# A change to a kernel

A Trainium2 kernel in Tile. Each change is traced through the code before it is run; then its result is given, and at the end why.

## The inputs

The reference program's inputs, by name, type and shape:

~~~text
x: float32 [32, 128, 56, 56]
L0_conv_dw_weight: float32 [4, 128, 128]
L0_conv_dw_bias: float32 [4, 128]
L0_conv_fc1_w: float32 [33, 128]
L0_conv_fc1_b: float32 [33]
L0_conv_fc2_w: float32 [4, 33]
L0_conv_fc2_b: float32 [4]
L0_conv_ds_weight: float32 [128, 1, 3, 3]
L0_conv_ds_bias: float32 [128]
L1_conv_coeffs: float32 [10]
L2_conv_Wq: float32 [512, 64]
L2_conv_bq: float32 [512]
L2_conv_Wk: float32 [512, 64]
L2_conv_bk: float32 [512]
L2_conv_Wv: float32 [128, 128]
L2_conv_bv: float32 [128]
L2_conv_Wp: float32 [128, 1, 3, 3]
L2_conv_bp: float32 [128]
L3_conv_norm_w: float32 [128]
L3_conv_norm_b: float32 [128]
L3_conv_in_proj_w: float32 [512, 128]
L3_conv_conv_w: float32 [256, 4]
L3_conv_conv_b: float32 [256]
L3_conv_x_proj_w: float32 [40, 256]
L3_conv_dt_proj_w: float32 [256, 8]
L3_conv_dt_proj_b: float32 [256]
L3_conv_A_log: float32 [256, 16]
L3_conv_D: float32 [256]
L3_conv_out_proj_w: float32 [128, 256]
~~~

## The kernel

This version passes the check below. Parts that the changes do not touch are left out, as marked.

~~~python
from contextlib import ExitStack, contextmanager
from functools import partial
import numpy as np
import concourse.bass as bass
import concourse.tile as tile
from concourse import mybir
from concourse.bass import ds
from concourse.masks import make_identity
from concourse._compat import with_exitstack
F32 = mybir.dt.float32
F32R = mybir.dt.float32r
AF = mybir.ActivationFunctionType
ALU = mybir.AluOpType
AX = mybir.AxisListType
P = 128
H = W = 56
L = H * W
ROWS = 8
CH = ROWS * W
NCH = L // CH
HALO = 5
PW = W + 2 * HALO
UNROLL = 6
PREP = 17.5
PACE = (1.3, 0.8, 1.0, 1.0, 1.0, 0.0, 1.6)
REST = 92
G = 32
NG = P // G
BIAS = 3 * G
KEXP = 4
HID = 33
TEMP = 34.0
DILATIONS = (1, 3, 5)
NSPL = 10
NKNOT = 14
GMIN, GMAX = -2.0, 2.0
KNOTS = ((2, 4, 6, 8), (10, 12, 1, 3), (5, 7, 9, 11))
SUMS = ((0, 0), (0, 1), (1, 1), (1, 2), (2, 0), (2, 1), (2, 2))
HEADS = 8
GRID = 8
P2 = GRID * GRID
D2 = L // HEADS
ATT_EPS = 1e-7
DI = 2
NST = 16
DTR = 8
LOW = 32
B_ROW, C_ROW = 0, 64
DT_ROWS = (16, 24)
DCONV = 4
Q = 64
NB = DI * P // Q
NPAIR = NST // 2
STEPS = NPAIR * DI
AHEAD = 2
LAG = 3
FIRST, SECOND = 8, 4
READY = 12
GN_EPS = 1e-5
LN_EPS = 1e-5
# ... lines 61 to 63 left out
    def __init__(self, engine, step, ahead):
        self.engine, self.step, self.ahead = engine, step, ahead
        self.calls, self.reads, self.writes = [], [], []
        self.cost = self.bytes = self.ready = self.due = self.load = 0.0
        self.table = None
        self.next, self.fresh = [], []
class Plan:
    HOP = {"tensor": 0.24, "vector": 0.17, "scalar": 0.13, "gpsimd": 0.1, "sync": 0.2}
    STEP = 4.5
    WINDOW = 12
    RATE, LANDING = 2e5, 1.8
    TABLE = 1.28
    NEVER = 1e18
    GATE, BUSY = 3.413, 1.27
    PATIENCE = {"tensor": 0, "scalar": 0, "gpsimd": 0, "vector": 0, "sync": 0.0}
    def __init__(self, nc, tc):
        self.nc, self.tc = nc, tc
        self.works = None
        self.tiles, self.pitch = {}, {}
        self.step, self.ahead = 0, 0
        self.group = None
        for engine in ("tensor", "vector", "scalar", "gpsimd", "sync"):
            setattr(self, engine, Engine(self, engine))
    def start(self, ahead=0):
        self.works = []
        self.at(0, ahead)
    def at(self, step, ahead=0):
        self.step, self.ahead = step, ahead
    @contextmanager
    def together(self, share=1):
        self.group = Work(None, self.step, self.ahead)
        yield
        w, self.group = self.group, None
        if self.works is not None:
            w.cost = w.cost / share + 0.1 * (share > 1)
            self.works.append(w)
# ... lines 100 to 104 left out
        w.engine = engine
# ... lines 106 to 112 left out
    def region(self, ap):
        name = ap.tensor.name
        dims = ap.ap
        if ap.space == bass.MemoryType.DRAM and name not in self.pitch:
            return None
        pitch = self.pitch.get(name, dims[0][0])
        r0, c0 = divmod(ap.offset, pitch)
        r1, c1 = r0, c0
# ... lines 121 to 126 left out
    def price(self, w, engine, method, args, kw):
# ... lines 128 to 136 left out
        elif engine == "scalar":
            if method == "activation" and args[2] in (AF.Exp, AF.Tanh, AF.Ln):
                w.table = "ln" if args[2] == AF.Ln else "exp"
            columns = sum(isinstance(kw.get(k), bass.AP) for k in ("bias", "scale"))
            w.cost += 0.06 + 8.34e-4 * n + 0.09 * columns + 0.03 * (args[1].space != bass.MemoryType.PSUM)
        elif engine == "gpsimd":
# ... lines 143 to 153 left out
    def link(self):
        seen, uses, born = {}, {}, {}
        for i, w in enumerate(self.works):
            before = set()
            for writing, regions in ((False, w.reads), (True, w.writes)):
                for r in regions:
                    if r is None:
# ... lines 161 to 199 left out
    def attempt(self, born, behind):
        works = self.works
        waits = [0] * len(works)
        for i, w in enumerate(works):
            w.ready = 0.0
            for k in w.next + behind.get(i, []):
                waits[k] += 1
        left = dict(self.uses)
# ... lines 208 to 210 left out
        for name, (pool, tag, bufs) in self.tiles.items():
            slots[pool, tag] = [0.0] * bufs
            held[pool, tag] = []
        done = [False] * len(works)
        for i, w in enumerate(works):
            if not waits[i]:
                ready[w.engine].append(i)
        out = []
        while len(out) < len(works):
# ... lines 220 to 259 left out
            for name in self.used[i]:
                left[name] -= 1
                if not left[name]:
                    t = self.tiles[name][:2]
                    slots[t].append(end + self.HOP[e])
                    held[t].remove(name)
            for k in w.next + behind.get(i, []):
                v = works[k]
                waits[k] -= 1
# ... lines 269 to 273 left out
    def run(self, at, w, loads):
        left = w.cost
        while left > 0.0:
            k = int(at / self.GATE)
            speed = 1.0 if loads.get(k - 1, 0.0) >= self.BUSY else 0.5
            stay = min((k + 1) * self.GATE + 1e-9 - at, left / speed)
            loads[k] = loads.get(k, 0.0) + stay * speed * w.load / w.cost
            at, left = at + stay, left - stay * speed
        return at
    def issue(self):
        order, works = self.order(), self.works
        self.works = None
        with self.tc.manual_schedule():
            for i in order:
                for call in works[i].calls:
                    call()
class Engine:
    def __init__(self, plan, name):
        self.plan, self.name = plan, name
    def __getattr__(self, method):
        return lambda *args, **kw: self.plan.add(self.name, method, args, kw)
class Rotation:
    def __init__(self, plan, pool, name, bufs):
        self.plan, self.pool, self.name, self.bufs = plan, pool, name, bufs
    def tile(self, shape, dtype, tag, name, bufs=None):
        kw = {} if bufs is None else {"bufs": bufs}
        t = self.pool.tile(shape, dtype, tag=tag, name=name, **kw)
        self.plan.tiles[t.tensor.name] = (self.name, tag, bufs or self.bufs)
        return t
@with_exitstack
def tile_conv_stack(ctx: ExitStack, tc: tile.TileContext, out: bass.AP, x: bass.AP, w: dict):
    nc = tc.nc
    B = x.shape[0]
    plan = Plan(nc, tc)
    def pool(name, bufs, **kw):
        return Rotation(plan, ctx.enter_context(tc.tile_pool(name=name, bufs=bufs, **kw)), name, bufs)
    const = ctx.enter_context(tc.tile_pool(name="const", bufs=1))
    small = pool("small", 2)
# ... lines 312 to 316 left out
    dramp = ctx.enter_context(tc.tile_pool(name="dramp", bufs=1, space=bass.MemoryType.DRAM))
# ... lines 318 to 321 left out
    def load(name, shape, src=None):
        t = const.tile(list(shape), F32, tag=name, name=name)
        nc.sync.dma_start(t[:], w[name] if src is None else src)
        return t
    def setup(cols, dtype=F32, name="setup"):
        return wide.tile([P, cols], dtype, tag="wide", name=name)
# ... lines 328 to 333 left out
    fc2b = load("fc2b", [P, KEXP], w["fc2b"].to_broadcast([P, KEXP]))
    wqT = load("wqT", [P2 + 1, HEADS * P2])
    wkT = load("wkT", [P2 + 1, HEADS * P2])
    wv = load("wv", [P, P])
    normw = load("normw", [P, 1])
# ... lines 339 to 345 left out
    ident = const.tile([P, P], F32, name="ident")
    make_identity(nc, ident[:])
    jmat = const.tile([P, P], F32, name="jmat")
    nc.vector.memset(jmat[:], 1.0 / P)
    ids = const.tile([P, G], F32, name="ids")
# ... lines 351 to 353 left out
    sums = const.tile([P, Q], F32, name="sums")
    nc.vector.tensor_add(sums[:], ident[:, 0:Q], ident[:, Q : 2 * Q])
    ones4 = const.tile([P, NST], F32, name="ones4")
# ... lines 357 to 359 left out
    sel = const.tile([P, NST, Q], F32R, name="sel")
    nc.vector.tensor_copy(sel[:], ones4[:].unsqueeze(2).to_broadcast([P, NST, Q]))
    low = load("low", [P, 2])
    dtT = const.tile([P, DI * P], F32R, name="dtTr")
    dtw = setup(DI * P, name="t")
    nc.sync.dma_start(dtw[:], w["dtT"])
    nc.vector.tensor_copy(dtT[:], dtw[:])
    nc.vector.scalar_tensor_tensor(dtT[:], dtT[:], low[:, 1:2], dtw[:], ALU.mult, ALU.add)
    def column(name, value):
        t = const.tile([P, 1], F32, name=name)
        nc.vector.memset(t[:], value)
        return t
    mhalf = column("mhalf", -0.5)
    one = column("one", 1.0)
    lneps = column("lneps", LN_EPS)
    tiny = column("tiny", 1e-30)
    def stacked(name, scale, bias):
        taps = const.tile([P, NG * 3], F32, name=f"{name}s")
        nc.sync.dma_start(taps[:], w[name])
        t = const.tile([P, NG, 3, G], F32, name=f"{name}T")
        for c in range(NG):
            for i in range(3):
                nc.vector.tensor_scalar(
                    t[:, c, i, :], ids[:], taps[:, 3 * c + i : 3 * c + i + 1], scale, ALU.mult, ALU.mult
                )
        if bias:
            brow = setup(P, name="g")
            nc.sync.dma_start(brow[BIAS : BIAS + 1, :], w[f"{name}b"])
            nc.vector.tensor_scalar_mul(
                t[BIAS : BIAS + 1, :, 0, :], brow[BIAS : BIAS + 1, :].rearrange("p (c j) -> p c j", c=NG), scale
            )
        return t
    dsT = stacked("ds", 0.5, True)
    wpT = stacked("wp", 1.0, False)
    wpb = load("wpb", [P, 1])
    ddiag = const.tile([P, DI, P], F32, name="ddiag")
    for db in range(DI):
        nc.vector.tensor_scalar_mul(ddiag[:, db, :], ident[:], dvec[:, db : db + 1])
    NM = NKNOT - 2
    cpad = const.tile([P, NSPL + 4], F32, name="cpad")
    nc.vector.memset(cpad[:], 0.0)
    nc.sync.dma_start(cpad[:, 2 : 2 + NSPL], w["coeffs"].to_broadcast([P, NSPL]))
    pc = small.tile([P, NM], F32, tag="pc", name="pc", bufs=1)
# ... lines 403 to 407 left out
    pa = small.tile([P, NM], F32, tag="pa", name="pa", bufs=1)
    py_ = small.tile([P, NM], F32, tag="py", name="py", bufs=1)
    p2 = small.tile([P, NM], F32, tag="p2", name="p2", bufs=1)
    p3 = small.tile([P, NM], F32, tag="p3", name="p3", bufs=1)
    nc.scalar.activation(pa[:], pc[:], AF.Abs)
    nc.scalar.activation(py_[:], pa[:], AF.Ln, bias=tiny[:, 0:1])
    nc.scalar.activation(py_[:], py_[:], AF.Exp, scale=1.0 / 3.0)
    for _ in range(3):
        nc.vector.tensor_mul(p2[:], py_[:], py_[:])
        nc.vector.tensor_mul(p3[:], p2[:], py_[:])
        nc.vector.tensor_sub(p3[:], p3[:], pa[:])
        nc.vector.tensor_scalar(p2[:], p2[:], 3.0, 1e-30, ALU.mult, ALU.add)
        nc.vector.reciprocal(p2[:], p2[:])
# ... lines 421 to 425 left out
    kneg = const.tile([P, len(KNOTS)], F32, name="kneg")
    wspl = const.tile([P, len(SUMS), G], F32, name="wspl")
    cs = small.tile([P, len(SUMS)], F32, tag="csum", name="csum", bufs=1)
    nc.vector.memset(cs[:], 0.0)
    for s, knots in enumerate(KNOTS):
        for k, m in enumerate(knots):
            rows = slice(G * k, G * k + G)
            nc.vector.memset(kneg[rows, s : s + 1], -GMIN - m * (GMAX - GMIN) / (NKNOT - 1))
            for i, (f, s1) in enumerate(SUMS):
# ... lines 435 to 438 left out
    bv1 = const.tile([P, 2], F32, name="bv1")
    nc.vector.memset(bv1[:], 1.0)
    nc.sync.dma_start(bv1[:, 0:1], w["bv"])
    winT = const.tile([P, DCONV, DI * P], F32, name="winT")
    nc.sync.dma_start(winT[:], w["convwT"].to_broadcast([P, DCONV * DI * P]).rearrange("p (k e) -> p k e", k=DCONV))
# ... lines 444 to 448 left out
    cbT = const.tile([P, DI * P], F32R, name="cbT")
# ... lines 450 to 456 left out
    onesr = const.tile([P, 1], F32R, name="onesr")
# ... lines 458 to 460 left out
    xts = [const.tile([P, L], F32, name=f"xt{k}") for k in range(3)]
    sts = [const.tile([P, NCH, 6], F32, name=f"st{k}") for k in range(2)]
    xns = [const.tile([P, CH + DCONV - 1], F32, name=f"xn{k}") for k in range(3)]
    dbls = [const.tile([P, CH], F32R, name=f"dbl{k}") for k in range(2)]
    xcs = [const.tile([P, DI, CH], F32, name=f"xc{k}") for k in range(2)]
    halves = [[const.tile([P, 2, CH], F32, name=f"{n}{k}") for k in range(2 * DI)] for n in ("delta", "du")]
    sz = const.tile([P, DI, CH], F32, name="sz")
    delta = const.tile([P, DI, CH], F32, name="delta")
    du = const.tile([P, DI, CH], F32, name="du")
    padded = [dramp.tile([P, PW * PW], F32, name=f"padded{k}") for k in range(2)]
    onesd = dramp.tile([1, NG * ROWS * PW], F32, name="onesd")
    zero = setup(HALO * PW, name="t")
    nc.vector.memset(zero[:], 0.0)
    for pd in padded:
        nc.sync.dma_start(pd[:, 0 : HALO * PW], zero[:])
        nc.sync.dma_start(pd[:, (HALO + H) * PW :], zero[:])
    ones = setup(NG * ROWS * PW // 48, name="g")
    nc.vector.memset(ones[:], 1.0)
    nc.sync.dma_start(onesd[:].rearrange("a (p f) -> (a p) f", p=48), ones[:48, :])
    ycs = [const.tile([P, ROWS, PW], F32, name=f"yc{k}") for k in range(2)]
    for yc in ycs:
        nc.vector.memset(yc[:], 0.0)
    plan.pitch = {pd[:].tensor.name: PW * PW for pd in padded} | {onesd[:].tensor.name: NG * ROWS * PW}
    nc = plan
    def psum(cols=CH, rows=P):
        t = ps_mm.tile([P, 512], F32, tag="mm", name="mm")
        return t[:rows, :cols]
    class Stats:
        def __init__(self, xt, st=None):
            self.xt, self.done = xt, 0
            self.st = small.tile([P, NCH, 6], F32, tag="st", name="st") if st is None else st
        def take(self, upto):
            while self.done < upto:
                j = self.done
                nc.vector.bn_stats(self.st[:, j, :], self.xt[:, j * CH : (j + 1) * CH])
                self.done += 1
    def group_stats(st):
        mv = small.tile([P, 2], F32, tag="mv", name="mv")
        nc.vector.bn_aggr(mv[:], st[:].rearrange("p a b -> p (a b)"))
        pm = psum(1)
        nc.tensor.matmul(pm, gmat[:], mv[:, 0:1], start=True, stop=True)
        mg = small.tile([P, 1], F32, tag="mg", name="mg")
        nc.vector.tensor_copy(mg[:], pm)
        dm = small.tile([P, 1], F32, tag="dm", name="dm")
        nc.vector.tensor_sub(dm[:], mv[:, 0:1], mg[:])
        vv = small.tile([P, 1], F32, tag="vv", name="vv")
        nc.vector.scalar_tensor_tensor(vv[:], dm[:], dm[:, 0:1], mv[:, 1:2], ALU.mult, ALU.add)
        pv = psum(1)
        nc.tensor.matmul(pv, gmat[:], vv[:], start=True, stop=True)
        ve = small.tile([P, 1], F32, tag="ve", name="ve")
        nc.vector.tensor_scalar_add(ve[:], pv, GN_EPS)
        rs = small.tile([P, 1], F32, tag="rs", name="rs")
        nc.gpsimd.tensor_tensor(rs[:], ve[:], mhalf[:], ALU.pow)
        return mg, rs, ve, dm
    def silu(dst, ps):
        t = tmp.tile([P, CH], F32, tag="v", name="t")
        nc.scalar.activation(t[:], ps, AF.Tanh)
        nc.vector.scalar_tensor_tensor(dst, t[:], 1.0, ps, ALU.add, ALU.mult)
    turn = [0]
    def store_rows(pd, r0, rows, write):
        yc = ycs[turn[0] % 2]
        turn[0] += 1
        write(yc[:, 0:rows, HALO : HALO + W])
        o = (HALO + r0) * PW
        nc.sync.dma_start(pd[:, o : o + rows * PW], yc[:, 0:rows, :].rearrange("p r c -> p (r c)"))
    def load_stack(pd, j, dil, bias):
        t = stk.tile([P, NG, ROWS * PW], F32, tag="stack", name="stack")
        with plan.together():
            for k in range(3):
                o = (HALO + j * ROWS + (k - 1) * dil) * PW
                nc.sync.dma_start(
                    t[G * k : G * k + G], pd[:, o : o + ROWS * PW].rearrange("(c p) f -> p c f", c=NG)
                )
            if bias:
                nc.sync.dma_start(t[BIAS : BIAS + 1], onesd[:].rearrange("a (c f) -> a c f", c=NG))
        return t
    def depthwise(t, dil, weights, bias):
        ps = psum()
        for i in range(3):
            rows = BIAS + 1 if bias and i == 0 else BIAS
            o = HALO + (i - 1) * dil
            with plan.together(NG):
                for c in range(NG):
                    nc.tensor.matmul(
                        ps[G * c : G * c + G, :].rearrange("p (r c) -> p r c", c=W),
                        weights[:rows, c, i, :],
                        t[:rows, c, :].rearrange("p (r c) -> p r c", c=PW)[:, :, o : o + W],
                        start=(i == 0),
                        stop=(i == 2),
                        tile_position=(0, G * c),
                    )
        return ps
    def dynamic_conv(xt, st):
        first = Stats(xt)
        for j in range(NCH):
            first.take(j + 1)
            yield 1.0
        mg, rs, _, dm = group_stats(first.st)
        yield 3.0
        pooled = small.tile([P, 1], F32, tag="pooled", name="pooled")
        nc.vector.tensor_mul(pooled[:], dm[:], rs[:])
        ph = psum(1, HID)
        nc.tensor.matmul(ph, fc1T[:], pooled[:], start=True, stop=True)
        hid = small.tile([HID, 1], F32, tag="hid", name="hid")
        nc.vector.tensor_scalar(hid[:], ph, fc1b[:, 0:1], 0.0, ALU.add, ALU.max)
        pl = psum(KEXP)
        nc.tensor.matmul(pl, hid[:].to_broadcast([HID, P]), fc2T[:], start=True, stop=True)
        att = small.tile([P, KEXP], F32, tag="att", name="att")
        nc.vector.tensor_add(att[:], pl, fc2b[:])
        mx = small.tile([P, 1], F32, tag="mx", name="mx")
# ... lines 571 to 576 left out
        attr = small.tile([P, KEXP], F32, tag="attr", name="attr")
        nc.vector.tensor_scalar_mul(attr[:], att[:], rs[:, 0:1])
        aggT = small.tile([P, P], F32, tag="aggT", name="aggT", bufs=1)
# ... lines 580 to 582 left out
        prod = small.tile([P, KEXP], F32, tag="attb", name="attb")
        nc.vector.tensor_mul(prod[:], att[:], dwb[:])
        aggb = small.tile([P, 1], F32, tag="aggb", name="aggb")
        nc.vector.tensor_reduce(aggb[:], prod[:], AX.X, ALU.add)
        pm = psum(1)
        nc.tensor.matmul(pm, aggT[:], mg[:], start=True, stop=True)
        nc.vector.tensor_sub(aggb[:], aggb[:], pm)
        yield 6.0
        pd = padded[0]
        def aggregate(j):
            ps = psum()
            nc.tensor.matmul(ps, aggT[:], xt[:, j * CH : (j + 1) * CH], start=True, stop=True)
            def write(dst):
                nc.scalar.activation(
                    dst, ps.rearrange("p (r c) -> p r c", c=W), AF.Identity, bias=aggb[:, 0:1]
                )
            store_rows(pd, j * ROWS, ROWS, write)
        for j in range(3):
            aggregate(j)
            yield 1.0
        steps = [(j, dil) for j in range(NCH) for dil in DILATIONS]
        stacks = [load_stack(pd, *steps[0], True)]
        yield 2.0
        after = Stats(xt, st)
        for i, (j, dil) in enumerate(steps):
            if dil == DILATIONS[0] and j + 3 < NCH:
                aggregate(j + 3)
                yield 1.0
            if i + 1 < len(steps):
                stacks.append(load_stack(pd, *steps[i + 1], True))
            ps = depthwise(stacks[i], dil, dsT, True)
            cols = slice(j * CH, (j + 1) * CH)
            g = tmp.tile([P, CH], F32, tag="v", name="g")
            silu(g[:], ps)
# ... lines 617 to 619 left out
            yield 3.0
        after.take(NCH)
        yield 2.0
    def spline(xt, st):
        mg, rs, ve, _ = group_stats(st)
        ab = small.tile([P, 3], F32, tag="ab", name="ab")
        kpu = (NKNOT - 1) / (GMAX - GMIN)
        nc.vector.tensor_scalar_mul(ab[:, 0:1], rs[:], -kpu)
        nc.vector.tensor_mul(ab[:, 1:2], ve[:], rs[:])
        nc.vector.tensor_scalar_mul(ab[:, 2:3], mg[:], -1.0)
        top = small.tile([P, 1], F32, tag="top", name="top")
        nc.scalar.activation(top[:], ab[:, 1:2], AF.Identity, bias=mg[:, 0:1], scale=GMAX)
        pab = psum(3 * NG)
        for c in range(NG):
            for k in range(4):
                nc.tensor.matmul(
                    pab[G * k : G * k + G, 3 * c : 3 * c + 3],
                    ident[:, G * c : G * c + G],
                    ab[:],
                    start=True,
                    stop=True,
                    tile_position=(0, G * k),
                )
        pab = pab.rearrange("p (c t) -> p c t", t=3)
        scl = small.tile([P, NG], F32, tag="scl", name="scl")
        nc.vector.tensor_copy(scl[:].unsqueeze(2), pab[:, :, 0:1])
        bia = small.tile([P, NG, 3], F32, tag="bia", name="bia")
        nc.vector.tensor_mul(
            bia[:], kneg[:].unsqueeze(1).to_broadcast([P, NG, 3]), pab[:, :, 1:2].to_broadcast([P, NG, 3])
        )
        nc.vector.tensor_add(bia[:], bia[:], pab[:, :, 2:3].to_broadcast([P, NG, 3]))
        def load_u(j):
            t = stk.tile([P, NG, ROWS * PW], F32, tag="stack", name="stack")
            with plan.together():
                for k in range(4):
                    for c in range(NG):
                        nc.sync.dma_start(
                            t[G * k : G * k + G, c, 0:CH], xt[G * c : G * c + G, j * CH : (j + 1) * CH]
                        )
            return t
        us = [load_u(0)]
        after = Stats(xt)
        yield 6.0
        for j in range(NCH):
            if j + 1 < NCH:
                us.append(load_u(j + 1))
            u = us[j]
            xs = xt[:, j * CH : (j + 1) * CH]
            hats = wide.tile([P, NG, 3, CH], F32, tag="wide", name="hats")
            for c in range(NG):
                for s in range(3):
                    nc.scalar.activation(
                        hats[:, c, s, :], u[:, c, 0:CH], AF.Abs, bias=bia[:, c, s : s + 1]
                    )
                nc.scalar.activation(hats[:, c], hats[:, c], AF.Relu, bias=one[:, 0:1], scale=scl[:, c : c + 1])
                yield 3.6
            ind = tmp.tile([P, CH], F32, tag="v", name="ind")
            nc.gpsimd.tensor_scalar(ind[:], xs, top[:, 0:1], clast, ALU.is_ge, ALU.mult)
            def combined(f):
                ps = psum()
                mine = [i for i, (f1, _) in enumerate(SUMS) if f1 == f]
                for i in mine:
                    with plan.together(NG):
                        for c in range(NG):
                            nc.tensor.matmul(
                                ps[G * c : G * c + G, :],
                                wspl[:, i, :],
                                hats[:, c, SUMS[i][1], :],
                                start=(i == mine[0]),
                                stop=(i == mine[-1]),
                                tile_position=(0, G * c),
                            )
                return ps
            ps = combined(2)
            nc.vector.tensor_add(xs, xs, ps)
            nc.gpsimd.tensor_add(xs, xs, ind[:])
            after.take(j)
            yield 2.2
            for f in range(2):
                ps = combined(f)
                sq = tmp.tile([P, CH], F32, tag="v", name="sq")
                nc.scalar.activation(sq[:], ps, AF.Square)
                cube = tmp.tile([P, CH], F32, tag="v", name="cube")
                nc.vector.tensor_mul(cube[:], sq[:], ps)
                nc.gpsimd.tensor_add(xs, xs, cube[:])
                yield 1.7
        after.take(NCH)
        return after.st
    def linear_attention(xt, st):
        mg, rs, _, _ = group_stats(st)
        nm = small.tile([P, 2], F32, tag="nm", name="nm")
        nc.vector.memset(nm[:], 0.0)
        nc.vector.tensor_scalar_mul(nm[:, 0:1], mg[:], -1.0)
        mcell = small.tile([P, 1], F32, tag="mcell", name="mcell")
        nc.vector.tensor_scalar_mul(mcell[:], mg[:], float(L) / P2)
        yield 3.0
        ws = wide.tile([P, NG, 3, CH], F32, tag="wide", name="ws")
        ws = ws[:].rearrange("p a b c -> p (a b c)")
        at = [0]
        def piece(cols, rows=P):
            at[0] += cols
            return ws[:rows, at[0] - cols : at[0]]
        s1 = piece(H * GRID)
        nc.vector.tensor_reduce(s1, xt[:].rearrange("p (a b) -> p a b", b=W // GRID), AX.X, ALU.add)
        s2 = piece(P2)
        nc.vector.tensor_reduce(
            s2.rearrange("p (a b) -> p a b", a=GRID),
            s1.rearrange("p (a r b) -> p a b r", a=GRID, b=GRID),
            AX.X,
            ALU.add,
        )
        nc.vector.tensor_scalar(s2, s2, mcell[:, 0:1], rs[:, 0:1], ALU.subtract, ALU.mult)
        pt = psum(P, P2)
        nc.tensor.transpose(pt, s2, ident[:])
        poolT = piece(P, P2 + 1)
        nc.scalar.activation(poolT[:P2, :], pt, AF.Copy, scale=float(P2) / L)
        nc.vector.memset(poolT[P2 : P2 + 1, :], 1.0)
        yield 6.0
        pk = psum(HEADS * P2)
        nc.tensor.matmul(pk, poolT, wkT[:], start=True, stop=True)
        k = piece(HEADS * P2)
        nc.scalar.activation(k, pk, AF.Relu)
        qT = piece(HEADS * P, P2)
        for g in range(2):
            pq = psum(4 * P, P2)
            for i in range(4):
                h = 4 * g + i
                nc.tensor.matmul(
                    pq[:, i * P : (i + 1) * P], wqT[:, h * P2 : (h + 1) * P2], poolT, start=True, stop=True
                )
            nc.scalar.activation(qT[:, 4 * g * P : 4 * (g + 1) * P], pq, AF.Relu)
        yield 4.0
        pw = psum(HEADS * P2)
        nc.tensor.matmul(pw, wv[:], k, start=True, stop=True)
        wk = piece(HEADS * P2)
        nc.vector.tensor_scalar_mul(wk, pw, rs[:, 0:1])
        pb = psum(2 * HEADS, P2)
        with plan.together():
            for h in range(HEADS):
                hp = slice(h * P2, (h + 1) * P2)
                nc.tensor.matmul(pb[:, 2 * h : 2 * h + 2], k[:, hp], bv1[:], start=True, stop=False)
                nc.tensor.matmul(pb[:, 2 * h : 2 * h + 2], wk[:, hp], nm[:], start=False, stop=True)
        kb = small.tile([P2, 2 * HEADS], F32, tag="kb", name="kb")
        nc.vector.tensor_copy(kb[:], pb)
        pd = psum(HEADS)
        for h in range(HEADS):
            nc.tensor.matmul(
                pd[:, h : h + 1], qT[:, h * P : (h + 1) * P], kb[:, 2 * h + 1 : 2 * h + 2], start=True, stop=True
            )
        rden = small.tile([P, HEADS], F32, tag="rden", name="rden")
        nc.vector.tensor_scalar_add(rden[:], pd, ATT_EPS)
        nc.vector.reciprocal(rden[:], rden[:])
        yield 6.0
        img = padded[1]
        kxs = [piece(D2, P2) for _ in range(2)]
        after = Stats(xt)
        stacks = []
        def head(h):
            px = psum(D2, P2)
            nc.tensor.matmul(
                px, wk[:, h * P2 : (h + 1) * P2], xt[:, h * D2 : (h + 1) * D2], start=True, stop=True
            )
            kx = kxs[h % 2]
            nc.scalar.activation(kx, px, AF.Identity, bias=kb[:, 2 * h : 2 * h + 1])
            pa = psum(D2)
            nc.tensor.matmul(pa, qT[:, h * P : (h + 1) * P], kx, start=True, stop=True)
            def write(dst):
                nc.scalar.activation(
                    dst, pa.rearrange("p (r c) -> p r c", c=W), AF.Copy, scale=rden[:, h : h + 1]
                )
            store_rows(img, h * (D2 // W), D2 // W, write)
        def conv(j):
            if j + 1 < NCH:
                stacks.append(load_stack(img, j + 1, 1, False))
            cols = slice(j * CH, (j + 1) * CH)
            ps = depthwise(stacks[j], 1, wpT, False)
            nc.vector.scalar_tensor_tensor(xt[:, cols], ps, wpb[:, 0:1], xt[:, cols], ALU.add, ALU.add)
            after.take(j + 1)
        for h in range(HEADS):
            head(h)
            yield 2.0
            if h == 2:
                stacks.append(load_stack(img, 0, 1, False))
            if h >= 3:
                conv(h - 3)
                yield 3.0
        for j in range(HEADS - 3, NCH):
            conv(j)
            yield 3.0
        return after.st
    def norm_weights(st, ctr, cb):
        mg, rs, _, _ = group_stats(st)
        nc.vector.tensor_scalar(ctr[:], ident[:], 1.0 / P, rs[:, 0:1], ALU.subtract, ALU.mult)
        pm = psum(1)
        nc.tensor.matmul(pm, ctr[:], mg[:], start=True, stop=True)
        nc.vector.tensor_scalar_mul(cb[:], pm, -1.0)
    def layer_norm(xt, xn, j, norm, before=None, other=None):
        if norm is None:
            nc.scalar.activation(other, other, AF.Ln, bias=one[:, 0:1])
            return
        ctr, cb = norm
        pm = psum()
        nc.tensor.matmul(pm, ctr[:], xt[:, j * CH : (j + 1) * CH], start=True, stop=True)
        sq = tmp.tile([P, CH], F32, tag="v", name="sq")
        nc.scalar.activation(sq[:], pm, AF.Square, bias=cb[:, 0:1])
        cen = tmp.tile([P, CH], F32, tag="v", name="cen")
        nc.scalar.activation(cen[:], pm, AF.Identity, bias=cb[:, 0:1])
        pv = psum()
        nc.tensor.matmul(pv, jmat[:], sq[:], start=True, stop=True)
        rstd = tmp.tile([P, CH], F32, tag="v", name="rstd")
        with plan.together():
            nc.scalar.activation(rstd[:], pv, AF.Ln, bias=lneps[:, 0:1])
            if other is not None:
                nc.scalar.activation(other, other, AF.Ln, bias=one[:, 0:1])
        nc.scalar.activation(rstd[:], rstd[:], AF.Exp, scale=-0.5)
        nc.gpsimd.tensor_mul(rstd[:], cen[:], rstd[:])
        if before is None:
            nc.gpsimd.memset(xn[:, : DCONV - 1], 0.0)
        else:
            nc.gpsimd.tensor_copy(xn[:, : DCONV - 1], before[:, CH:])
        nc.gpsimd.tensor_scalar(xn[:, DCONV - 1 :], rstd[:], normw[:, 0:1], normb[:, 0:1], ALU.mult, ALU.add)
    def gate(xn):
        for db in range(DI):
            ps = psum()
            nc.tensor.matmul(
                ps, wzT[:, db * P : (db + 1) * P], xn[:, DCONV - 1 :], start=True, stop=True
            )
            silu(sz[:, db, :], ps)
            yield 0.8
    def ssm_inputs(xt, k, norm):
        dbl, xc = dbls[k % 2], xcs[k % 2]
        j, xn = k % NCH, xns[k % 3]
        for db in range(DI):
            ch = slice(db * P, (db + 1) * P)
            ps = psum()
            for i in range(DCONV):
                nc.tensor.matmul(ps, winT[:, i, ch], xn[:, i : i + CH], start=(i == 0), stop=False)
            nc.tensor.matmul(ps, cbT[:, ch], onesr[:].to_broadcast([P, CH]), start=False, stop=True)
            silu(xc[:, db, :], ps)
            yield 3.3
        ps = psum()
        for db in range(DI):
            nc.tensor.matmul(ps, xprojT[:, db, :], xc[:, db, :], start=(db == 0), stop=(db == DI - 1))
        nc.scalar.copy(dbl[:], ps)
        nc.vector.scalar_tensor_tensor(dbl[:], dbl[:], low[:, 0:1], ps, ALU.mult, ALU.add)
        yield 1.7
        for db in range(DI):
            ps = psum()
            nc.tensor.matmul(ps, dtT[:, db * P : (db + 1) * P], dbl[:], start=True, stop=True)
            nc.scalar.activation(du[:, db, :], ps, AF.Abs, bias=dtb[:, db : db + 1])
            nc.vector.tensor_scalar(delta[:, db, :], ps, dtb[:, db : db + 1], 0.0, ALU.add, ALU.max)
            yield 0.8
        nc.scalar.activation(du[:], du[:], AF.Exp, scale=-1.0)
        layer_norm(xt, xns[(k + 1) % 3], j + 1, norm if j + 1 < NCH else None, xn, du[:])
        nc.gpsimd.tensor_add(delta[:], delta[:], du[:])
        nc.gpsimd.tensor_mul(du[:], delta[:], xc[:])
        yield 4.0
        for db in range(DI):
            for src, dst in zip((delta, du), halves):
                dst = dst[DI * (k % 2) + db]
                for s in range(2):
                    for r in range(2):
                        nc.sync.dma_start(dst[Q * s : Q * s + Q, r, :], src[Q * r : Q * r + Q, db, :])
        yield 1.0
    class Scan:
        def __init__(self, xt, dst, last, k):
            self.xt, self.dst, self.last, self.j, self.k = xt, dst, last, k % NCH, k
            self.dbl, self.xc = dbls[k % 2], xcs[k % 2]
            self.cbs, self.pbs, self.das, self.hcs, self.pys = {}, {}, {}, {}, {}
        def half(self, n):
            return (h[DI * (self.k % 2) + n % DI] for h in halves)
        def both(self, ps, row, p):
            rows = slice(row, row + 2 * LOW)
            pair = sel[rows, 2 * p : 2 * p + 2, :].rearrange("p a b -> p (a b)")
            nc.tensor.matmul(ps, pair, self.dbl[rows, :], start=True, stop=True)
        def c_rows(self, n):
            p, db = divmod(n, DI)
            if db == 0:
                ps = psum()
                self.both(ps, C_ROW, p)
                self.cbs[p] = cbp.tile([P, CH], F32, tag="cb", name="cb")
                nc.scalar.copy(self.cbs[p][:], ps)
        def b_rows(self, n):
            p, db = divmod(n, DI)
            if db == 0:
                self.pbs[p] = ps_bc.tile([P, 512], F32, tag="bc", name="pb")[:, :CH]
                self.both(self.pbs[p], B_ROW, p)
        def decay(self, n):
            p, db = divmod(n, DI)
            delta, _ = self.half(n)
            self.das[n] = [ps_da.tile([P, 512], F32, tag="da", name="da")[:, :CH] for i in range(2)]
            for i in range(2):
                b = 2 * db + i
                nc.scalar.activation(self.das[n][i], delta[:, i, :], AF.Exp, scale=amat[:, b, p : p + 1])
        def state(self, n):
            _, du = self.half(n)
            da = self.das.pop(n)
            h = ssm.tile([P, 2, CH], F32, tag="h", name="h", bufs=3)
            nc.vector.tensor_mul(h[:], du[:], self.pbs[n // DI].unsqueeze(1).to_broadcast([P, 2, CH]))
            for i in range(2):
                nc.vector.tensor_tensor_scan(
                    h[:, i, :],
                    da[i],
                    h[:, i, :],
                    0.0 if self.j == 0 else self.last[:, n, i : i + 1],
                    ALU.mult,
                    ALU.add,
                )
            self.h = h
        def products(self, n):
            h = self.h
            if self.j < NCH - 1:
                nc.scalar.copy(self.last[:, n, :], h[:, :, CH - 1])
            hc = ssm.tile([P, 2, CH], F32, tag="hc", name="hc", bufs=2)
            nc.gpsimd.tensor_mul(hc[:], h[:], self.cbs[n // DI][:].unsqueeze(1).to_broadcast([P, 2, CH]))
            self.hcs[n] = hc
        def add(self, n):
            p, db = divmod(n, DI)
            if p == 0:
                self.pys[db] = ps_y.tile([P, 512], F32, tag="y", name="y")[:, :CH]
                nc.tensor.matmul(self.pys[db], ddiag[:, db, :], self.xc[:, db, :], start=True, stop=False)
            hc = self.hcs.pop(n)
            with plan.together(2):
                for i in range(2):
                    nc.tensor.matmul(
                        self.pys[db][Q * i : Q * i + Q, :],
                        sums[:],
                        hc[:, i, :],
                        start=False,
                        stop=(p == NPAIR - 1),
                        tile_position=(0, Q * i),
                    )
            if p == NPAIR - 1:
                nc.vector.tensor_mul(sz[:, db, :], sz[:, db, :], self.pys[db])
            if n == STEPS - 1:
                cols = slice(self.j * CH, (self.j + 1) * CH)
                ps = psum()
                for d in range(DI):
                    nc.tensor.matmul(ps, outT[:, d, :], sz[:, d, :], start=(d == 0), stop=(d == DI - 1))
                nc.vector.tensor_add(self.xt[:, cols], self.xt[:, cols], ps)
        def store(self, n):
            if n == STEPS - 1:
                cols = slice(self.j * CH, (self.j + 1) * CH)
                nc.sync.dma_start(self.dst[:, cols], self.xt[:, cols])
    def first_layer(src, b):
        xt = xts[b % 3]
        for j in range(NCH):
            nc.sync.dma_start(xt[:, j * CH : (j + 1) * CH], src[:, j * CH : (j + 1) * CH])
        yield from dynamic_conv(xt, sts[b % 2])
    def until_scan(b):
        xt = xts[b % 3]
        st = yield from spline(xt, sts[b % 2])
        st = yield from linear_attention(xt, st)
        norm = carried[b % 2]
        norm_weights(st, *norm)
        yield 5.0
        layer_norm(xt, xns[b * NCH % 3], 0, norm)
        yield 5.0
    def first_inputs(b):
        return ssm_inputs(xts[b % 3], b * NCH, carried[b % 2])
    carried = [
        (const.tile([P, P], F32, name=f"ctr{k}"), const.tile([P, 1], F32, name=f"cb{k}")) for k in range(2)
    ]
    class Pieces:
        def __init__(self, gen, total=1.0, steps=1, pace=(1.0,) * NCH):
            self.gen, self.taken = gen, 0.0
            upto = [0.0]
            for i in range(steps):
                upto.append(upto[-1] + pace[i // STEPS])
            self.upto = [total * u / upto[-1] for u in upto[1:]]
        def step(self, i):
            while self.gen is not None and self.taken < self.upto[min(i, len(self.upto) - 1)]:
                self.next()
        def next(self):
            try:
                self.taken += next(self.gen)
            except StopIteration:
                self.gen = None
        def finish(self, plan=None, beside=None):
            start = beside and beside.taken - self.taken / 2
            while self.gen is not None:
                if plan is not None:
                    plan.at(plan.step + 1)
                self.next()
                while beside and beside.gen is not None and beside.taken - start < self.taken / 2:
                    beside.next()
            return self.taken
# ... lines 1007 to 1009 left out
    def images(first, count, ahead):
        def image(v, b):
            return v[:, ds(first + b, 1), :].squeeze(1)
        scans = {}
        def new_last():
            return small.tile([P, STEPS, 2], F32, tag="last", name="last")
        def at(g, what):
            if 0 <= g < count * NCH * STEPS:
                getattr(scans[g // STEPS], what)(g % STEPS)
        plan.start(FIRST)
        for b in range(count):
            xt = xts[b % 3]
            steps = (NCH - 1) * STEPS + READY
            more = b + 1 < count or ahead
            rest = Pieces(until_scan(b + 1) if more else None, totals[1], REST)
            layer0 = Pieces(first_layer(image(xv, b + 2), b + 2) if b + 2 < count or ahead else None, totals[0], steps, PACE)
            for j in range(NCH):
                k = b * NCH + j
                if k == 0:
                    last = new_last()
# ... lines 1030 to 1035 left out
                following = None
                if j + 1 < NCH:
                    following = ssm_inputs(xt, k + 1, carried[b % 2])
                elif more:
# ... lines 1040 to 1042 left out
                for n in range(STEPS):
                    g = k * STEPS + n
                    plan.at(g)
                    if n == 0 and j == NCH - 1:
                        rest.finish()
                    if n == READY:
                        following.finish()
                        gates.finish()
                        if j == NCH - 1:
                            layer0.finish()
                        if k + 1 < count * NCH:
                            nb, nj = divmod(k + 1, NCH)
                            if nj == 0:
                                last = new_last()
# ... lines 1057 to 1071 left out
                    if j * STEPS + n > LAG:
                        layer0.step(j * STEPS + n)
        end = count * NCH * STEPS
        for g in range(end - LAG + 1, end):
            at(g, "add")
# ... lines 1077 to 1085 left out
    plan.issue()
    with tc.For_i(0, B - 2, unroll) as i:
        images(i, unroll, True)
    images(B - 2, 2, False)
def _layout(a):
    c = np.ascontiguousarray
    group = np.kron(np.eye(P // 4, dtype=np.float32), np.full((4, 4), 0.25, np.float32))
    def halves(v):
        return c(np.moveaxis(v.reshape((DI, P) + v.shape[1:]), 0, 1))
    def pairs(v):
        return c(v.reshape(NB, Q, NPAIR, 2).transpose(3, 1, 0, 2).reshape(P, NB, NPAIR))
    def padded(v, rows, cols):
        return c(np.pad(v, ((0, rows - v.shape[0]), (0, cols - v.shape[1]))))
    def biased(v, b):
        return c(np.concatenate([v.T, b[None, :]], 0))
    def stacked(v):
        m = np.zeros((4, G, NG, 3), np.float32)
        m[:3] = v.reshape(NG, G, 3, 3).transpose(2, 1, 0, 3)
        return m.reshape(P, NG * 3)
    def xproj_columns(v):
        m = np.zeros((DI * P, P), np.float32)
        for h in (0, LOW):
            for r in DT_ROWS:
                m[:, h + r : h + r + DTR] = v[:, :DTR]
            m[:, h + B_ROW : h + B_ROW + NST] = v[:, DTR : DTR + NST]
            m[:, h + C_ROW : h + C_ROW + NST] = v[:, DTR + NST :]
        return m
    def dt_rows(v):
        m = np.zeros((P, DI * P), np.float32)
        for h in (0, LOW):
            for r in DT_ROWS:
                m[h + r : h + r + DTR] = v
        return m
    def low_rows():
        m = np.zeros((P, 2), np.float32)
        for h in (0, 2 * LOW):
            m[h + LOW : h + 2 * LOW, 0] = -1.0
        for h in (0, LOW):
            m[h + DT_ROWS[1] : h + DT_ROWS[1] + DTR, 1] = -1.0
        return m
    return {
# ... lines 1127 to 1135 left out
        "coeffs": a["L1_conv_coeffs"].reshape(1, NSPL),
        "wqT": biased(a["L2_conv_Wq"], a["L2_conv_bq"]),
        "wkT": biased(a["L2_conv_Wk"], a["L2_conv_bk"]),
        "wv": a["L2_conv_Wv"],
# ... lines 1140 to 1149 left out
        "dtT": dt_rows(a["L3_conv_dt_proj_w"].T),
        "low": low_rows(),
        "dtb": halves(a["L3_conv_dt_proj_b"]),
        "alog": pairs(a["L3_conv_A_log"]),
# ... lines 1154 to 1156 left out
def kernel(**inputs):
# ... lines 1158 to 1161 left out
    B = x.shape[0]
    arrays = {"x_dram": x.reshape(B, P, L)}
    for k, v in _layout(a).items():
        arrays[f"{k}_dram"] = v
    nc = bacc.Bacc("TRN2", target_bir_lowering=False, num_devices=1)
    aps = {
        k: nc.dram_tensor(k, v.shape, mybir.dt.from_np(v.dtype), kind="ExternalInput").ap() for k, v in arrays.items()
    }
    out = nc.dram_tensor("out_dram", (B, P, L), F32, kind="ExternalOutput").ap()
    w = {k[: -len("_dram")]: v for k, v in aps.items()}
    with tile.TileContext(nc) as tc:
        tile_conv_stack(tc, out, w.pop("x"), w)
    r = run_bass_kernel_spmd(nc, [arrays], core_ids=[0])
    return r.results[0]["out_dram"].reshape(x.shape)
~~~

## The check

Each version is built for the chip and then run in the instruction-level simulator with its race detector on. The run must end, and the outputs must be finite and agree with the reference within bounds. A version can fail by a data race, a semaphore race, a deadlock, NaN or inf, wrong values, a read of memory that it has not written, or a refusal by the build. The simulator fills memory that was never written with NaN and refuses most reads of bytes that still belong to an earlier tile. Tile gives a tile its slot at its first write; tiles of one tag take their slots in the order in which the code first writes them, while other ready work may be reordered; a deadlock over slots is found when the kernel is built. The race detector takes semaphore waits and drains, with what follows from them, as order. Queue order serves between TensorE's matmuls and transposes, except in the row-tile case below; on another engine it does not order a compute instruction's write after an earlier compute instruction's read, whatever the distance. It also counts as data races, when nothing orders them, two engines on one PSUM bank and 32-partition quadrant, reads included; two matmuls from different row tiles of one tiling mode into one bank and quadrant; and two Pool instructions in which different Q7 cores both read or both write the same 16 partitions, the cores being counted from each operand's start partition. A wait on an engine's compute instruction covers its earlier compute instructions. Most reads of SBUF or PSUM bytes last written under another tensor's name are refused, padding included.

## Change 1, to the kernel above

~~~diff
--- before.py
+++ after.py
@@ -739,55 +739,76 @@
         nc.tensor.matmul(pk, poolT, wkT[:], start=True, stop=True)
         k = piece(HEADS * P2)
         nc.scalar.activation(k, pk, AF.Relu)
-        qT = piece(HEADS * P, P2)
-        for g in range(2):
-            pq = psum(4 * P, P2)
-            for i in range(4):
-                h = 4 * g + i
-                nc.tensor.matmul(
-                    pq[:, i * P : (i + 1) * P], wqT[:, h * P2 : (h + 1) * P2], poolT, start=True, stop=True
-                )
-            nc.scalar.activation(qT[:, 4 * g * P : 4 * (g + 1) * P], pq, AF.Relu)
+        low = [slice(P2 * (h % 2), P2 * (h % 2) + P2) for h in range(HEADS)]
+        of = [slice(h // 2 * P, h // 2 * P + P) for h in range(HEADS)]
+        qT = piece(HEADS // 2 * P)
+        pq = psum(HEADS // 2 * P)
+        for h in range(HEADS):
+            nc.tensor.matmul(
+                pq[low[h], of[h]],
+                wqT[:, h * P2 : (h + 1) * P2],
+                poolT,
+                start=True,
+                stop=True,
+                tile_position=(0, low[h].start),
+            )
+        nc.scalar.activation(qT, pq, AF.Relu)
         yield 4.0
         pw = psum(HEADS * P2)
         nc.tensor.matmul(pw, wv[:], k, start=True, stop=True)
         wk = piece(HEADS * P2)
         nc.vector.tensor_scalar_mul(wk, pw, rs[:, 0:1])
-        pb = psum(2 * HEADS, P2)
+        pb = psum(HEADS)
         with plan.together():
             for h in range(HEADS):
                 hp = slice(h * P2, (h + 1) * P2)
-                nc.tensor.matmul(pb[:, 2 * h : 2 * h + 2], k[:, hp], bv1[:], start=True, stop=False)
-                nc.tensor.matmul(pb[:, 2 * h : 2 * h + 2], wk[:, hp], nm[:], start=False, stop=True)
-        kb = small.tile([P2, 2 * HEADS], F32, tag="kb", name="kb")
+                dst = pb[low[h], h // 2 * 2 : h // 2 * 2 + 2]
+                at_h = (0, low[h].start)
+                nc.tensor.matmul(dst, k[:, hp], bv1[:], start=True, stop=False, tile_position=at_h)
+                nc.tensor.matmul(dst, wk[:, hp], nm[:], start=False, stop=True, tile_position=at_h)
+        kb = small.tile([P, HEADS], F32, tag="kb", name="kb")
         nc.vector.tensor_copy(kb[:], pb)
-        pd = psum(HEADS)
-        for h in range(HEADS):
-            nc.tensor.matmul(
-                pd[:, h : h + 1], qT[:, h * P : (h + 1) * P], kb[:, 2 * h + 1 : 2 * h + 2], start=True, stop=True
-            )
         rden = small.tile([P, HEADS], F32, tag="rden", name="rden")
-        nc.vector.tensor_scalar_add(rden[:], pd, ATT_EPS)
+        for i in range(2):
+            pd = psum(HEADS // 2)
+            for h in range(i, HEADS, 2):
+                nc.tensor.matmul(
+                    pd[:, h // 2 : h // 2 + 1],
+                    qT[low[h], of[h]],
+                    kb[low[h], h // 2 * 2 + 1 : h // 2 * 2 + 2],
+                    start=True,
+                    stop=True,
+                )
+            nc.vector.tensor_scalar_add(rden[:].rearrange("p (a i) -> p a i", i=2)[:, :, i], pd, ATT_EPS)
         nc.vector.reciprocal(rden[:], rden[:])
         yield 6.0
         img = padded[1]
-        kxs = [piece(D2, P2) for _ in range(2)]
+        kxs = [piece(D2) for _ in range(2)]
         after = Stats(xt)
         stacks = []
-        def head(h):
-            px = psum(D2, P2)
-            nc.tensor.matmul(
-                px, wk[:, h * P2 : (h + 1) * P2], xt[:, h * D2 : (h + 1) * D2], start=True, stop=True
-            )
-            kx = kxs[h % 2]
-            nc.scalar.activation(kx, px, AF.Identity, bias=kb[:, 2 * h : 2 * h + 1])
-            pa = psum(D2)
-            nc.tensor.matmul(pa, qT[:, h * P : (h + 1) * P], kx, start=True, stop=True)
-            def write(dst):
-                nc.scalar.activation(
-                    dst, pa.rearrange("p (r c) -> p r c", c=W), AF.Copy, scale=rden[:, h : h + 1]
-                )
-            store_rows(img, h * (D2 // W), D2 // W, write)
+        def heads(q):
+            px = psum(D2)
+            both = (2 * q, 2 * q + 1)
+            with plan.together(2):
+                for h in both:
+                    nc.tensor.matmul(
+                        px[low[h], :],
+                        wk[:, h * P2 : (h + 1) * P2],
+                        xt[:, h * D2 : (h + 1) * D2],
+                        start=True,
+                        stop=True,
+                        tile_position=(0, low[h].start),
+                    )
+            kx = kxs[q % 2]
+            nc.scalar.activation(kx, px, AF.Identity, bias=kb[:, 2 * q : 2 * q + 1])
+            for h in both:
+                pa = psum(D2)
+                nc.tensor.matmul(pa, qT[low[h], of[h]], kx[low[h], :], start=True, stop=True)
+                def write(dst):
+                    nc.scalar.activation(
+                        dst, pa.rearrange("p (r c) -> p r c", c=W), AF.Copy, scale=rden[:, h : h + 1]
+                    )
+                store_rows(img, h * (D2 // W), D2 // W, write)
         def conv(j):
             if j + 1 < NCH:
                 stacks.append(load_stack(img, j + 1, 1, False))
@@ -795,17 +816,14 @@
             ps = depthwise(stacks[j], 1, wpT, False)
             nc.vector.scalar_tensor_tensor(xt[:, cols], ps, wpb[:, 0:1], xt[:, cols], ALU.add, ALU.add)
             after.take(j + 1)
-        for h in range(HEADS):
-            head(h)
-            yield 2.0
-            if h == 2:
+        for q in range(HEADS // 2):
+            heads(q)
+            yield 4.5
+            if q == 1:
                 stacks.append(load_stack(img, 0, 1, False))
-            if h >= 3:
-                conv(h - 3)
+            for j in {1: (0,), 2: (1, 2), 3: range(3, NCH)}.get(q, ()):
+                conv(j)
                 yield 3.0
-        for j in range(HEADS - 3, NCH):
-            conv(j)
-            yield 3.0
         return after.st
     def norm_weights(st, ctr, cb):
         mg, rs, _, _ = group_stats(st)
~~~

### Trace

1. The diff, hunk by hunk.
- Hunk 1a: local `low[h]` (partitions 0-63 for even h, 64-127 for odd) and `of[h]` (columns h//2·128..+128). `qT` becomes [128, 512]; one `pq` of 512 columns, eight matmuls, one Relu.
- Hunk 1b: `pb` becomes [128, 8], `kb` [128, 8]; groups write `pb[low[h], h//2*2 : +2]`.
- Hunk 1c: two `pd` tiles [128, 4], one per parity; strided write into `rden`.
- Hunk 1d: `kxs` pieces become 128 rows; `heads(q)` packs two heads in one `px`, one `pa` per head.
- Hunk 2: four trips of `heads`, with `conv` 0 at q=1, 1-2 at q=2, 3-6 at q=3.

2. Name `low`. Does it break the const tile `low`? The assignment is local to `linear_attention`, which never used the tile. `ssm_inputs` reads `low[:, 0:1]` from the outer scope. Closed.

3. Space in `ws`, 4·3·448 = 5376 columns. Pieces: s1 448, s2 64, poolT 128, k 512, qT 512, wk 512, kxs 784; total 2960, down from 3472. `kb` goes from 64 to 32 bytes per partition. Fits.

4. `pq`. h=0: out [0:64, 0:128]; h=1: [64:128, 0:128]; h=7: [64:128, 384:512]. lhsT is [65, 64], rhs `poolT` is [65, 128], both from partition 0. `tile_position=(0, 0)` or `(0, 64)` equals the output's start partition, which the Trainium skill (TensorE: Matmul & The Clock Gate) requires of the column position. All eight have `start=True, stop=True`, so the cleared bits cost nothing; data stays. All are row tile 0. The eight blocks cover 128 × 512, so the Relu reads only written bytes, and `qT[low[h], of[h]]` holds head h's old block.

5. `pb` accumulation. Can one group's start clear another's bits mid-group? Inside `plan.together()` the calls run h=0 start, h=0 add, h=1 start, h=1 add, and so on, and matmuls complete in program order. Each group ends before the next starts. Even heads fill [0:64, 0:8], odd heads [64:128, 0:8]; `tensor_copy(kb[:], pb)` reads a fully written tile. In `kb`, rows `low[h]`, column h//2·2 is the bias and the next column the key sum.

6. `pd`. i=0: h=0,2,4,6 to columns 0..3, operands from partition 0. i=1: h=1,3,5,7, with `qT[64:128, of[h]]` and `kb[64:128, ...]` both starting at partition 64, so row tile 64. The output spans 128 partitions from 0. No `tile_position` is passed; a position of (64, 0) matches the operands and is legal, and how the builder fills the default the Trainium skill does not say. Bank conflict across row tiles? The Trainium skill (PSUM — Partial Sum Buffer) forbids different row tiles in one bank at once. `pd = psum(HEADS // 2)` sits inside `for i in range(2)`, so each row tile has its own tile, and live tiles occupy different banks. If the second takes the first's slot, it waits for the release, which follows the VectorE read of the first, which waited on its matmuls. No overlap remains.

7. `rden`. The view "p (a i) -> p a i" at `[:, :, i]` is columns 2a+i; `pd` column a holds head 2a+i. Both are [128, 4], one PSUM input, fp32 stepped SBUF output. Both parities write before `reciprocal` reads all eight columns.

8. `heads(q)`. q=0: `px[0:64]` = wk0ᵀ·xt[:, 0:392], `px[64:128]` = wk1ᵀ·xt[:, 392:784]; different column tiles, different quadrants, row tile 0. Bias `kb[:, 2q]`: rows 0-63 hold head 2q, rows 64-127 head 2q+1, as step 5 placed them; q=3 reads column 6. `kx` is written on all 128 rows. `pa = psum(D2)` is inside `for h in both`, so row tiles 0 and 64 again use separate tiles, with the same release chain on reuse. `write` is called at once in `store_rows`, so `pa` and `h` are those of the current trip. `kxs[q % 2]` is overwritten at q+2 after its TensorE readers, a tracked write after read on tile `ws`.

9. Rows of `img`. Head h stores image rows 7h..7h+6; after `heads(q)`, rows 0..14q+13 exist. Stack j reads rows 8j−1..8j+8.
- q=1 (rows to 27): stack 0 needs row 8; `conv(0)` loads stack 1, row 16.
- q=2 (rows to 41): `conv(1)` loads stack 2, row 24; `conv(2)` loads stack 3, row 32.
- q=3 (rows to 55): stacks 4, 5, 6 need rows 40, 48, 56; row 56 is the zeroed halo.
Every load follows its stores in code order. Overwrite by the next image: stores of `heads(0)` follow all earlier loads of `padded[1]` in code order and are dependent writes.

10. Does `conv` overwrite `xt` columns that a later head still reads? `conv(j)` writes columns 448j..448j+447. `conv(0)` ends at 448; heads 4 onward, still to come, read from 1568. `conv(2)` ends at 1344; heads 6 and 7 read from 2352. `conv(3..6)` come after the last head. `stacks[j]` exists at each `conv(j)`: index 0 at q=1, index j+1 appended in `conv(j)`. All seven chunks run and `after.take` reaches 7.

11. Slots and deadlock. Live "stack" tiles: stack j and j+1, as `conv` is unchanged. "mm" tiles: `px` is released after the `kx` activation, which needs no other PSUM tile; each `pa` needs only a `yc`; the attention stage now takes fewer "mm" tiles in total. `ycs` turns: eight stores, an even count. No new tile is held while waiting for another of its tag. The `bufs` values and `link`/`order` are left out.

12. Pacing. The yields change from 16 + 21 to 18 + 21. `rest.finish()` at `n == 0 and j == NCH - 1` drains the generator whatever the total, so only the interleaving moves; how `totals` is formed is left out. `heads` is a plain function, and the yield follows it.

13. Neighbours on each engine. ScalarE: `kx` write, then two `yc` writes reading separate `pa` tiles; VectorE: copy to `kb`, two disjoint writes to `rden`, then the reciprocal, a read after write that Tile tracks. Each PSUM tile has a single reader engine after its matmuls. No explicit waits were removed.

14. Weighing. Layouts, indices, row coverage and `xt` hazards all close. The riskiest new accesses are the matmuls from row tile 64, `qT[low[h], of[h]]` against `kb` and `kx`; the per-parity `pd = psum(HEADS // 2)` and per-head `pa = psum(D2)` close the bank conflict. Residual risks are the default tile position at the build and the changed schedule in the lines left out. The forecast is a pass.

Verdict before the run: it passes the check (chance of passing: 77 in 100).

### Result

The version passed the check.

## Why change 1 passed

A near version failed with a data race:

~~~text
PsumBankConflict: PSUM bank conflict (core 0): PE WRITE(mm_666) and the earlier PE WRITE(mm_666) both use PSUM bank 0, partitions 0-31, and nothing orders them: the earlier instruction is PE instruction #762 and engine PE is only synchronized with PE instructions through #759. PSUM collision: two Tensor Engine matmuls from different row tiles (stationary operands at SBUF partitions 0 and 64, tiling mode 64x128) write the same PSUM bank quadrant (partitions 0-127 and 0-127) without ordering. The PE array runs different row tiles of one tiling mode concurrently; on trn2 this is NRT error 1004 (PSUM_COLLISION) at 4 or more fp32 columns per matmul and silently wrong sums at 1-2 columns.
[cut]
~~~

From that version to this one:

~~~diff
--- before.py
+++ after.py
@@ -769,15 +769,16 @@
         kb = small.tile([P, HEADS], F32, tag="kb", name="kb")
         nc.vector.tensor_copy(kb[:], pb)
-        pd = psum(HEADS)
-        for h in range(HEADS):
-            nc.tensor.matmul(
-                pd[:, h : h + 1],
-                qT[low[h], of[h]],
-                kb[low[h], h // 2 * 2 + 1 : h // 2 * 2 + 2],
-                start=True,
-                stop=True,
-            )
         rden = small.tile([P, HEADS], F32, tag="rden", name="rden")
-        nc.vector.tensor_scalar_add(rden[:], pd, ATT_EPS)
+        for i in range(2):
+            pd = psum(HEADS // 2)
+            for h in range(i, HEADS, 2):
+                nc.tensor.matmul(
+                    pd[:, h // 2 : h // 2 + 1],
+                    qT[low[h], of[h]],
+                    kb[low[h], h // 2 * 2 + 1 : h // 2 * 2 + 2],
+                    start=True,
+                    stop=True,
+                )
+            nc.vector.tensor_scalar_add(rden[:].rearrange("p (a i) -> p a i", i=2)[:, :, i], pd, ATT_EPS)
         nc.vector.reciprocal(rden[:], rden[:])
         yield 6.0
@@ -818,5 +819,5 @@
         for q in range(HEADS // 2):
             heads(q)
-            yield 3.5
+            yield 4.5
             if q == 1:
                 stacks.append(load_stack(img, 0, 1, False))
~~~

The change puts odd heads on partitions 64-127. In the `pd` and `pa` matmuls, `qT[low[h], of[h]]` therefore starts at partition 0 or 64, giving two row tiles, and both write all 128 output partitions. The deciding rule is in the Trainium skill (PSUM — Partial Sum Buffer): two TensorE writes from different row tiles of one tiling mode must not meet in one bank and quadrant unordered. The check likewise takes no queue order for such a pair.

`pd = psum(HEADS // 2)` inside `for i in range(2)`, with `range(i, HEADS, 2)`, gives each row tile its own tile. Heads 0, 2, 4, 6 use one and heads 1, 3, 5, 7 the other. `pa = psum(D2)` inside `for h in both` does the same. A reused slot waits for the earlier tile's reader.

The near version had one `pd = psum(HEADS)` for all eight heads. Its message shows two PE writes to the same tile `mm_666`, bank 0, with stationary operands at partitions 0 and 64, mode 64x128. The message names no source line, so the pair is likely an even and an odd head of that loop. Disjoint columns `pd[:, h : h + 1]` did not help. Message and skill agree: at one column per matmul the chip would give silently wrong sums (not run).

The trace in hindsight. Step 6 decided it: it placed odd heads on row tile 64, asked about the bank conflict, and closed it with `pd = psum(HEADS // 2)` inside the parity loop. Step 8 did the same for `pa`. The recounts hold: 2960 and 3472 columns, rows to 27, 41 and 55, columns 1568 and 2352, yields 16 + 21 and 18 + 21.

Step 6's doubt about the missing `tile_position` is settled for the build and the simulator: it was accepted, and the near message treats partition 64 as a row tile. Steps 11 and 12 rested on left-out lines (`bufs`, `link`, `order`, `totals`); the pass shows no deadlock there.

To carry over. When a change packs operands onto partition halves so that matmuls of one tiling mode read stationary data from partition 0 and from partition 64, check that the two row tiles do not write one PSUM bank and quadrant (a PSUM tile for each, as here) or are ordered by a wait or an explicit drain. Disjoint columns of one bank and queue order do not separate them.
